# Attention pipeline re-scheduled: the routing group choice moves to a later step, with instruction order changed on four engines and the waits for the shared PSUM tiles rewritten

A Trainium2 kernel in raw Bass, reviewed for correctness before it was run.

## The reference

~~~python
import numpy as np
import jax
import jax.numpy as jnp
def _softmax(x, axis=-1):
    return jax.nn.softmax(x, axis=axis)
def _gelu(x):
    return jax.nn.gelu(x, approximate=True)
def _silu(x):
    return jax.nn.silu(x)
def _sigmoid(x):
    return jax.nn.sigmoid(x)
def _layernorm(x, axis=-1, eps=1e-05):
    m = jnp.mean(x, axis=axis, keepdims=True)
    v = jnp.var(x, axis=axis, keepdims=True)
    return (x - m) / jnp.sqrt(v + eps)
def _scatter_add(tgt, idx, src, axis=0):
    return tgt.at[idx].add(src)
def _segment_sum(src, seg, n):
    return jax.ops.segment_sum(src, seg, n)
kernel_name = 'mk_seq_preln_d1_jaxref_r8_1fc711'
def setup_inputs(seed: int=0):
    np.random.seed(seed)
    _w = jnp.asarray
    def _L0_attn_setup():
        import jax, jax.numpy as jnp
        import numpy as np
        B, S, D_MODEL, D_K = (4, 256, 128, 1)
        D_QKV = D_MODEL * D_K
        MASK_NEG = -9000000000000000.0
        def _scaled_dot_product_attention(q, k, v):
            d_k = k.shape[-1]
            scores = jnp.einsum('bqd,bkd->bqk', q, k) / jnp.sqrt(jnp.float32(d_k))
            scores = jnp.triu(scores, k=0)
            scores = jnp.where(scores == 0, MASK_NEG, scores)
            attn = jax.nn.softmax(scores, axis=-1)
            return jnp.einsum('bqk,bkd->bqd', attn, v)
        key = jax.random.key(seed)
        kx, kw = jax.random.split(key)
        x = jax.random.normal(kx, (B, S, D_MODEL), dtype=jnp.float32)
        W = jax.random.normal(kw, (D_MODEL, 3 * D_QKV), dtype=jnp.float32) * (1.0 / np.sqrt(D_MODEL))
        return {'x': x, 'W': W}
    _L0_attn_in = _L0_attn_setup()
    def _L0_ffn_setup():
        import jax, jax.numpy as jnp
        import numpy as np
        D_MODEL = 128
        FFN_DIM = 256
        NUM_EXPERTS = 8
        NUM_GROUPS = 4
        EXPERTS_PER_GROUP = NUM_EXPERTS // NUM_GROUPS
        TOP_K = 2
        GROUPS_TOP_K = 1
        EPS = 1e-09
        def _topk_normalized(scores, k):
            vals, idx = jax.lax.top_k(scores, k)
            vals = vals / (jnp.sum(vals, axis=-1, keepdims=True) + EPS)
            return (vals, idx)
        key = jax.random.key(seed)
        ks = jax.random.split(key, 6)
        B, S = (2, 128)
        x = jax.random.normal(ks[0], (B, S, D_MODEL), dtype=jnp.float32)
        sd = 0.02
        macro_w = jax.random.normal(ks[1], (D_MODEL, NUM_GROUPS), dtype=jnp.float32) * sd
        micro_w = jax.random.normal(ks[2], (NUM_GROUPS, D_MODEL, EXPERTS_PER_GROUP), dtype=jnp.float32) * sd
        gate_w = jax.random.normal(ks[3], (NUM_EXPERTS, D_MODEL, FFN_DIM), dtype=jnp.float32) * sd
        up_w = jax.random.normal(ks[4], (NUM_EXPERTS, D_MODEL, FFN_DIM), dtype=jnp.float32) * sd
        down_w = jax.random.normal(ks[5], (NUM_EXPERTS, FFN_DIM, D_MODEL), dtype=jnp.float32) * sd
        return {'x': x, 'macro_w': macro_w, 'micro_w': micro_w, 'gate_w': gate_w, 'up_w': up_w, 'down_w': down_w}
    _L0_ffn_in = _L0_ffn_setup()
    _d = {'L0_attn_x': _L0_attn_in['x'], 'L0_attn_W': _L0_attn_in['W'], 'L0_ffn_macro_w': _L0_ffn_in['macro_w'], 'L0_ffn_micro_w': _L0_ffn_in['micro_w'], 'L0_ffn_gate_w': _L0_ffn_in['gate_w'], 'L0_ffn_up_w': _L0_ffn_in['up_w'], 'L0_ffn_down_w': _L0_ffn_in['down_w']}
    _x0 = _d['L0_attn_x']
    _d['L0_attn_x'] = jax.random.normal(jax.random.fold_in(jax.random.key(seed), 1), (16, 512, 128), dtype=_x0.dtype)
    del _x0
    return _d
def reference(L0_attn_x, L0_attn_W, L0_ffn_macro_w, L0_ffn_micro_w, L0_ffn_gate_w, L0_ffn_up_w, L0_ffn_down_w):
    def _L0_attn_ref(x, W):
        import jax, jax.numpy as jnp
        import numpy as np
        B, S, D_MODEL, D_K = (4, 256, 128, 1)
        D_QKV = D_MODEL * D_K
        MASK_NEG = -9000000000000000.0
        def _scaled_dot_product_attention(q, k, v):
            d_k = k.shape[-1]
            scores = jnp.einsum('bqd,bkd->bqk', q, k) / jnp.sqrt(jnp.float32(d_k))
            scores = jnp.triu(scores, k=0)
            scores = jnp.where(scores == 0, MASK_NEG, scores)
            attn = jax.nn.softmax(scores, axis=-1)
            return jnp.einsum('bqk,bkd->bqd', attn, v)
        qkv = jnp.einsum('bsd,df->bsf', x, W)
        q, k, v = jnp.split(qkv, 3, axis=-1)
        return _scaled_dot_product_attention(q, k, v)
    def _L0_ffn_ref(x, macro_w, micro_w, gate_w, up_w, down_w):
        import jax, jax.numpy as jnp
        import numpy as np
        D_MODEL = 128
        FFN_DIM = 256
        NUM_EXPERTS = 8
        NUM_GROUPS = 4
        EXPERTS_PER_GROUP = NUM_EXPERTS // NUM_GROUPS
        TOP_K = 2
        GROUPS_TOP_K = 1
        EPS = 1e-09
        def _topk_normalized(scores, k):
            vals, idx = jax.lax.top_k(scores, k)
            vals = vals / (jnp.sum(vals, axis=-1, keepdims=True) + EPS)
            return (vals, idx)
        B, S, D = x.shape
        T = B * S
        xf = x.reshape(T, D)
        macro_scores = jax.nn.sigmoid(xf @ macro_w)
        mv, mi = _topk_normalized(macro_scores, GROUPS_TOP_K)
        macro_full = jnp.sum(jax.nn.one_hot(mi, NUM_GROUPS, dtype=xf.dtype) * mv[..., None], axis=1)
        micro_scores = jax.nn.sigmoid(jnp.einsum('td,gde->tge', xf, micro_w))
        uv, ui = _topk_normalized(micro_scores, TOP_K)
        micro_full = jnp.sum(jax.nn.one_hot(ui, EXPERTS_PER_GROUP, dtype=xf.dtype) * uv[..., None], axis=2)
        w = (macro_full[:, :, None] * micro_full).reshape(T, NUM_EXPERTS)
        gate = jax.nn.silu(jnp.einsum('td,edf->tef', xf, gate_w))
        up = jnp.einsum('td,edf->tef', xf, up_w)
        h = gate * up
        out = jnp.einsum('te,tef,efd->td', w, h, down_w)
        return out.reshape(B, S, D)
    x = L0_attn_x
    x = x + _L0_attn_ref(_layernorm(x, axis=-1), L0_attn_W)
    x = x + _L0_ffn_ref(_layernorm(x, axis=-1), L0_ffn_macro_w, L0_ffn_micro_w, L0_ffn_gate_w, L0_ffn_up_w, L0_ffn_down_w)
    return x
_drawn_inputs = setup_inputs
def setup_inputs(seed=0):
    import zlib
    import numpy as np
    out = dict(_drawn_inputs(seed))
    spreads = {}
    factors = {'L0_ffn_macro_w': 8.0,
     'L0_ffn_micro_w': 8.0,
     'L0_ffn_gate_w': 8.0,
     'L0_ffn_up_w': 8.0,
     'L0_ffn_down_w': 8.0}
    for name, (base, spread) in spreads.items():
        noise = np.random.default_rng([zlib.crc32(name.encode()), seed]).standard_normal(out[name].shape)
        drawn = base * np.exp(spread * noise) if base else spread * noise
        out[name] = jnp.asarray(drawn.astype(out[name].dtype))
    for name, factor in factors.items():
        out[name] = (out[name] * factor).astype(out[name].dtype)
    return out
~~~

## The kernel before

This version passed the check below.

Parts that the change does not touch are left out, as marked.

~~~python
import concourse.bass as bass
from concourse import mybir
from contextlib import ExitStack
F32 = mybir.dt.float32
F32R = mybir.dt.float32r
BF16 = mybir.dt.bfloat16
F16 = mybir.dt.float16
I32 = mybir.dt.int32
ALU = mybir.AluOpType
ACT = mybir.ActivationFunctionType
AX = mybir.AxisListType
P = 128
class Turn:
    def __init__(self, ring, trip, off):
        self.ring, self.trip, self.off = ring, trip, off
        self.buf = off % ring
        self.number = off if isinstance(trip, int) else ring * trip + off
        self.round = off // ring if isinstance(trip, int) else trip + off // ring
    def __add__(self, d):
        return Turn(self.ring, self.trip, self.off + d)
    def __sub__(self, d):
        return self + -d
# ... lines 23 to 26 left out
def preln_attention_moe_kernel(nc, x_d, w_d, macro_d, micro_d, gate_d, up_d, down_d, out_d):
    B, S, D = x_d.shape
    NT = S // P
    T = B * S
    G, _, EPG = micro_d.shape
    F = gate_d.shape[2]
    EF = EPG * F
    NC = EF // P
    NL = G + G * EPG
    SCALE = 1.0 / float(D) ** 0.5
    MASKED = -2.0 ** 53
    ALL_MASKED = 1e14
    LN_EPS, TOP_EPS = 1e-5, 1e-9
    WIDTH = [S - P * i for i in range(NT)]
    OFF = [sum(WIDTH[:i]) for i in range(NT)]
    SW = sum(WIDTH)
    NEGMEAN, RSTD, WGT, TOKEN, RW = D, D + 1, D + 2, D + 4, D + 8
    REGION = T + P
    SLOTS = T // P + G - 1
    ROWS = G * REGION + (G - 1) * P
    R1 = 3
    R2 = 8
    STEPS = [list(range(-1, 6)), (2, 5), list(range(15, 20))]
    assert B == 16 and NT == 4 and R1 * 5 + 1 == B and SLOTS == 67
    scratch = nc.dram_tensor("sorted_rows", [ROWS, RW], F32).ap()
    ctx = ExitStack()
    with ctx:
        def sb(name, shape, dt=F32):
            return ctx.enter_context(nc.sbuf_tensor(name, shape, dt))
        def sem(name):
            return ctx.enter_context(nc.semaphore(name))
# ... lines 58 to 149 left out
        bank = [ctx.enter_context(nc.psum_tensor(f"bank{i}", [P, 512], F32)) for i in range(8)]
# ... lines 151 to 189 left out
        vt_ready = sem("vt_ready")
        vt_done = sem("vt_done")
        o_ready = sem("o_ready")
        masked_found = sem("masked_found")
# ... lines 194 to 198 left out
        log_ready = sem("log_ready")
        exp_done = sem("exp_done")
        route = sem("route")
        counted = sem("counted")
        pos_ready = sem("pos_ready")
        place_step = sem("place_step")
        end_ready = sem("end_ready")
        table = sem("table")
# ... lines 207 to 224 left out
        N_CONST = 9
        LN1, RES, X1, LN2, ROUTE, COUNT, RSTD1, RSTD2 = 4, 2, 14, 4, 15, 3, 4, 3
        TABLE = 12
# ... lines 228 to 252 left out
        def _(sp):
            def load_x(n):
                if n.has(R1):
                    sp.wait_ge(ln1_norm, (n - R1).count(LN1, LN1))
                sp.dma_start(xin[n.buf][:, :, :], x_v[bass.ds(n.number, 1), :, :, :].rearrange("b p i d -> (b p) i d")
                             if not isinstance(n.trip, int) else x_v[n.off]).then_inc(x_in[n.buf], 16)
            def load_res(n):
                if n.has(R1):
                    sp.wait_ge(resid_step, (n - R1).count(RES, RES))
                sp.dma_start(xres[n.buf][:, :, :], x_v[bass.ds(n.number, 1), :, :, :].rearrange("b p i d -> (b p) i d")
                             if not isinstance(n.trip, int) else x_v[n.off]).then_inc(res_in[n.buf], 16)
            load_x(Turn(R1, 0, 0))
            load_x(Turn(R1, 0, 1))
# ... lines 266 to 304 left out
        def _(pool):
# ... lines 306 to 352 left out
                pool.wait_ge(x1_step, n.count(X1, X1))
                if n.has(1):
                    pool.wait_ge(rstd2, n.count(RSTD2, 0))
                end_waits(pool)
                nc.gpsimd.tensor_scalar(vareps2[:, :], meanvar2[:, :, 1], LN_EPS, None, ALU.add).then_inc(rstd2, 1)
                nc.gpsimd.tensor_scalar(row[n.buf][:, :, NEGMEAN], meanvar2[:, :, 0], -1.0, None, ALU.mult).then_inc(rstd2, 1)
                pool.wait_ge(rstd2, n.count(RSTD2, 1))
                nc.gpsimd.tensor_tensor(row[n.buf][:, :, RSTD], vareps2[:, :], halfneg[:, :], ALU.pow).then_inc(rstd2, 1)
            def scatter(n):
                pool.wait_ge(place_step, n.count(2, 2))
                pool.wait_ge(route, n.count(ROUTE, ROUTE))
                pool.wait_ge(tokens_noted, n.count(1, 1))
                pool.wait_ge(rstd2, n.count(RSTD2, RSTD2))
                end_waits(pool)
                for i in range(NT):
                    nc.gpsimd.indirect_dma_start(
                        out=scratch, out_offset=bass.IndirectOffsetOnAxis(ap=place[n.buf][:, i:i + 1], axis=0),
                        in_=row[n.buf][:, i, :], in_offset=None).then_inc(scattered[n.buf], 16)
            def residual(n):
                pool.wait_ge(masked_found, n.count(1, 1))
                pool.wait_ge(vt_done, n.count(1, 1))
                if n.has(R1):
                    pool.wait_ge(x1_step, (n - R1).count(X1, X1))
                nc.gpsimd.tensor_tensor(resid[n.buf][:, :, :], vtot[n.buf][:, None, :].to_broadcast([P, NT, D]),
                                        u512[n.buf][:, :, None].to_broadcast([P, NT, D]), ALU.mult).then_inc(resid_step, 1)
                pool.wait_ge(res_in[n.buf], n.round * 16 + 16)
                pool.wait_ge(resid_step, n.count(RES, 1))
                nc.gpsimd.tensor_tensor(resid[n.buf][:, :, :], resid[n.buf][:, :, :], xres[n.buf][:, :, :],
                                        ALU.add).then_inc(resid_step, 1)
            def count(n):
                pool.wait_ge(route, n.count(ROUTE, 7))
                pk = pick[n.buf]
                nc.gpsimd.tensor_tensor(pairs[:, :, :], pk[:, 0:2, :], pk[:, 2:4, :], ALU.add).then_inc(counted, 1)
                pool.wait_ge(counted, n.count(COUNT, 1))
                nc.gpsimd.tensor_tensor(four[:, :], pairs[:, 0, :], pairs[:, 1, :], ALU.add).then_inc(counted, 1)
                pool.wait_ge(counted, n.count(COUNT, 2))
                nc.gpsimd.tensor_tensor(carry[(n + 1).buf][:, :], carry[n.buf][:, :], four[:, :], ALU.add).then_inc(counted, 1)
            def token_numbers(n):
                if n.has(R1):
                    pool.wait_ge(scattered[n.buf], (n - R1).round * 16 * NT + 16 * NT)
                end_waits(pool)
                ids = row[n.buf][:, :, TOKEN].bitcast(I32)
                nc.gpsimd.tensor_scalar(ids, ids, float(R1 * S), None, ALU.add).then_inc(tokens_noted, 1)
            def step(k):
                if live(k, 3):
                    deviations2(k - 3)
                if live(k, 4):
                    count(k - 4)
                if live(k, 2):
                    residual(k - 2)
                if live(k, -1):
                    deviations1(k + 1)
                if live(k, 4):
                    scatter(k - 4)
                if live(k, 2):
                    token_numbers(k - 2)
            attention_steps(pool, step)
            def normalise(s):
                pool.wait_ge(rows_in[s.buf], s.round * 16 + 16)
                if s.has(R2):
                    pool.wait_ge(yT_ready, (s - R2).count(1, 1))
                end_waits(pool)
                rt = rowin[s.buf]
                nc.gpsimd.tensor_scalar(yn[s.buf][:, :], rt[:, 0:D], rt[:, NEGMEAN:NEGMEAN + 1], rt[:, RSTD:RSTD + 1],
                                        ALU.add, ALU.mult).then_inc(yn_done, 1)
            def send(s):
                pool.wait_ge(out_done, s.count(1, 1))
                end_waits(pool)
                nc.gpsimd.indirect_dma_start(
                    out=out_d.rearrange("b s d -> (b s) d"),
                    out_offset=bass.IndirectOffsetOnAxis(ap=rowin[s.buf][:, TOKEN:TOKEN + 1].bitcast(I32), axis=0),
                    in_=outb[s.buf][:, :], in_offset=None, bounds_check=T - 1, oob_is_err=False
                ).then_inc(out_sent[s.buf], 16)
            AHEAD = R2 // 2
            for s in range(AHEAD):
                normalise(Turn(R2, 0, s))
            for s in range(AHEAD):
                normalise(Turn(R2, 0, s + AHEAD))
                send(Turn(R2, 0, s))
            with pool.Fori(0, 7) as trip:
                for r in range(R2):
                    normalise(Turn(R2, trip, R2 + r))
                    send(Turn(R2, trip, AHEAD + r))
            for s in range(7 * R2 + AHEAD, SLOTS):
                if s + AHEAD < SLOTS:
                    normalise(Turn(R2, 0, s + AHEAD))
                send(Turn(R2, 0, s))
            for r in range(R2):
                pool.wait_ge(out_sent[r], 16 * ((SLOTS - 1 - r) // R2 + 1))
        @block.scalar
        def _(act):
            act.dma_start(wqkv[:, :], w_d).then_inc(w_in, 16)
            act.dma_start(wrout[:, 0:G], macro_d).then_inc(r_in, 16)
            act.dma_start(wrout[:, G:NL].rearrange("p (g e) -> p g e", e=EPG),
                          micro_d.rearrange("g p e -> p g e")).then_inc(r_in, 16)
            for v, dst in enumerate((wqT, wkT)):
                act.wait_ge(wT_ready, 1)
                nc.scalar.activation(dst[:, :], ps_z[:, v * D:(v + 1) * D], ACT.Copy).then_inc(wT_done, 1)
            act.wait_ge(wqk_ready, 1)
            nc.scalar.activation(wqk[:, :], ps_s[0][:, 0:D], ACT.Copy).then_inc(wqk_done, 1)
# ... lines 453 to 457 left out
            def copy_probsT(n, m):
                act.wait_ge(pT_ready, n.count(NT, m + 1))
                w = S - m * P
                nc.scalar.activation(probsT[m][:, 0:w], ps_pt[m % 2][:, 0:w], ACT.Copy).then_inc(pT_done, 1)
            def copy_x2T(n):
                act.wait_ge(x2T_ready, n.count(1, 1))
                nc.scalar.activation(x2T[:, :], ps_tr[:, :], ACT.Copy).then_inc(x2T_done, 1)
            def exp_logits(n):
                act.wait_ge(log_ready, n.count(1, 1))
                if n.has(1):
                    act.wait_ge(route, (n - 1).count(ROUTE, 1))
                nc.scalar.activation(elog[:, :, :], ps_log, ACT.Exp, scale=-1.0).then_inc(exp_done, 1)
            def copy_zT(n):
                act.wait_ge(z_ready, n.count(1, 1))
                nc.scalar.activation(zT[:, :], ps_z[:, :], ACT.Copy).then_inc(z_done, 1)
            def copy_xT(n):
                act.wait_ge(xT_ready, n.count(1, 1))
                nc.scalar.activation(xnT[n.buf][:, :], ps_tr[:, :], ACT.Copy,
                                     accum_out=xsum[n.buf][:, :]).then_inc(xT_done, 1)
            def copy_vtot(n):
                act.wait_ge(vt_ready, n.count(1, 1))
                if n.has(R1):
                    act.wait_ge(resid_step, (n - R1).count(RES, RES))
                nc.scalar.activation(vtot[n.buf][:, :], ps_vtot, ACT.Copy).then_inc(vt_done, 1)
            def upper_weights(g):
                act.wait_ge(e_in[g], 16 * 3)
                nc.scalar.activation(wguh[:, g, :], wgu[:, g, :], ACT.Copy).then_inc(wh_done, 1)
                nc.scalar.activation(wds[:, g, :, 0, :], wd[:, g, :, :], ACT.Copy).then_inc(wh_done, 1)
            def norm1(n):
                act.wait_ge(rstd1, n.count(RSTD1, RSTD1))
                if n.has(R1):
                    act.wait_ge(z_ready, (n - R1).count(1, 1))
                for i in range(NT):
                    nc.scalar.activation(xn[n.buf][:, i, :], xin[n.buf][:, i, :], ACT.Identity,
                                         bias=norm1s[n.buf][:, i, 0:1], scale=norm1s[n.buf][:, i, 1:2]).then_inc(ln1_norm, 1)
            def copy_q(n):
                act.wait_ge(q_ready, n.count(1, 1))
                nc.scalar.activation(qT[n.buf][:, :], ps_o[:, :], ACT.Copy).then_inc(q_done, 1)
            def step(k):
                if isinstance(k.trip, int) and k.off == 0:
                    upper_weights(0)
                if isinstance(k.trip, int) and k.off == B + 2:
                    upper_weights(2)
                    upper_weights(3)
                if live(k, 2):
                    copy_probsT(k - 2, 0)
                    copy_probsT(k - 2, 1)
                    copy_probsT(k - 2, 2)
                if live(k, 1):
                    softmax_exp(k - 1, 0)
                if live(k, 2):
                    copy_probsT(k - 2, 3)
                if live(k, 3):
                    copy_x2T(k - 3)
                if live(k, 2):
                    copy_zT(k - 2)
                if live(k, 0):
                    norm1(k)
                if live(k, 1):
                    softmax_exp(k - 1, 1)
                    softmax_exp(k - 1, 2)
                if live(k, 3):
                    exp_logits(k - 3)
                if live(k, 0):
                    copy_xT(k)
                if live(k, 1):
                    softmax_exp(k - 1, 3)
                    copy_vtot(k - 1)
                if live(k, 0):
                    copy_q(k)
                if isinstance(k.trip, int) and k.off == 0:
                    upper_weights(1)
            attention_steps(act, step)
            act.wait_ge(consts, N_CONST)
            nc.scalar.activation(silu_first[:, :], ones[:, 0:1], ACT.Silu)
            def step2(s):
                if slot_live(s, -1):
                    n = s + 1
                    act.wait_ge(yT_ready, n.count(1, 1))
                    if n.has(2):
                        act.wait_ge(u_ready, (n - 2).count(1, 1))
                    nc.scalar.activation(yh[n.buf % 2][:, :], ps_y[:, 0:P], ACT.Copy).then_inc(yh_done, 1)
                if slot_live(s, 0):
                    act.wait_ge(g_ready, s.count(1, 1))
                    if s.has(2):
                        act.wait_ge(h_done, (s - 2).count(EPG, EPG))
                    nc.scalar.activation(act_g[s.buf % 2][:, :], ps_g[s.buf % 2][:, :], ACT.Silu).then_inc(silu_done, 1)
                if slot_live(s, 1):
                    n = s - 1
                    act.wait_ge(hT_ready, n.count(1, 1))
                    if n.has(2):
                        act.wait_ge(y_ready, (n - 2).count(1, 1))
                    nc.scalar.activation(hh[n.buf % 2][:, :], ps_ht[:, :], ACT.Copy).then_inc(hh_done, 1)
            expert_steps(act, step2)
        @block.vector
        def _(dve):
            def place_rows(n):
                dve.wait_ge(pos_ready, n.count(1, 1))
                nc.vector.tensor_tensor(posm[:, :, :], ps_pos, pick[n.buf][:, :, :], ALU.mult).then_inc(place_step, 1)
                yield
                dve.wait_ge(place_step, n.count(2, 1))
                with nc.allow_low_precision(reason="whole numbers below 2**24, summed in float32"):
                    nc.vector.tensor_reduce(out=place[n.buf][:, :], in_=posm[:, :, :], op=ALU.add,
                                            axis=AX.X).then_inc(place_step, 1)
                yield
            def mask_scores(n, i):
                dve.wait_ge(s_ready, n.count(NT, i + 1))
                w = WIDTH[i]
                nc.vector.tensor_scalar(zmask[i % 2][:, 0:w], ps_s[i % 2][:, 0:w], 0.0, MASKED, ALU.is_equal,
                                        ALU.mult).then_inc(zero_found, 1)
                yield
                dve.wait_ge(zero_found, n.count(NT, i + 1))
                if n.has(1) or i >= 2:
                    dve.wait_ge(p_done, n.count(NT, i - 1))
                end_waits(dve)
                nc.vector.tensor_tensor_reduce(out=negs[i % 2][:, 0:w], in0=ps_s[i % 2][:, 0:w],
                                               in1=zmask[i % 2][:, 0:w], scale=-SCALE, scalar=3.0e38,
                                               op0=ALU.add, op1=ALU.min,
                                               accum_out=negmax[n.buf][:, i:i + 1]).then_inc(s_masked, 1)
                yield
            def find_masked(n):
                dve.wait_ge(s_masked, n.count(NT, NT))
                if n.has(R1):
# ... lines 581 to 583 left out
                yield
            def stats1(n):
                dve.wait_ge(x_in[n.buf], n.round * 16 + 16)
                if n.has(1):
# ... lines 588 to 598 left out
            def norm2(n):
# ... lines 600 to 602 left out
                for i in range(NT):
                    nc.vector.tensor_scalar(xn2[n.buf][:, i, :], row[n.buf][:, i, 0:D], row[n.buf][:, i, NEGMEAN:NEGMEAN + 1],
                                            row[n.buf][:, i, RSTD:RSTD + 1], ALU.add, ALU.mult).then_inc(ln2_norm, 1)
                    yield
            def new_x(n):
                dve.wait_ge(p_done, n.count(NT, NT))
                nc.vector.reciprocal(rsum[:, :], psums[n.buf][:, :]).then_inc(x1_step, 1)
# ... lines 610 to 635 left out
            def routed(n, done):
                dve.wait_ge(route, n.count(ROUTE, done))
            def pick_group(n):
                def after(done):
                    routed(n, done)
                dve.wait_ge(exp_done, n.count(1, 1))
                nc.vector.tensor_scalar(elog1[:, :, :], elog[:, :, :], 1.0, None, ALU.add).then_inc(route, 1)
                yield
# ... lines 644 to 654 left out
                nc.vector.tensor_tensor(rank[:, :, :], istop[:, :, :], prefer[:, :, :], ALU.mult).then_inc(route, 1)
                yield
                after(5)
                nc.vector.tensor_reduce(out=toprank[:, :], in_=rank[:, :, :], op=ALU.max, axis=AX.X).then_inc(route, 1)
                yield
                after(6)
                nc.vector.tensor_tensor(pick[n.buf][:, :, :], rank[:, :, :],
                                        toprank[:, :, None].to_broadcast([P, NT, G]), ALU.is_equal).then_inc(route, 1)
                yield
            def pick_experts(n):
                def after(done):
                    routed(n, done)
                after(7)
                nc.vector.tensor_tensor(micro[:, :, :, :], sig[:, :, G:NL].rearrange("p i (g e) -> p i g e", e=EPG),
                                        pick[n.buf][:, :, :, None].to_broadcast([P, NT, G, EPG]),
                                        ALU.mult).then_inc(route, 1)
                nc.vector.tensor_scalar(tope[:, :], top[:, :], TOP_EPS, None, ALU.add).then_inc(route, 1)
                yield
                after(9)
                nc.vector.tensor_reduce(out=msel[:, :, :], in_=micro[:, :, :, :].rearrange("p i g e -> p i e g"),
                                        op=ALU.add, axis=AX.X).then_inc(route, 1)
                yield
                after(10)
                nc.vector.tensor_tensor(msum[:, :], msel[:, :, 0], msel[:, :, 1], ALU.add).then_inc(route, 1)
                yield
                after(11)
                nc.vector.scalar_tensor_tensor(out=wden[:, :], in0=msum[:, :], scalar=TOP_EPS, in1=tope[:, :],
                                               op0=ALU.add, op1=ALU.mult).then_inc(route, 1)
                yield
                after(12)
                nc.vector.reciprocal(wrec[:, :], wden[:, :]).then_inc(route, 1)
                yield
                after(13)
                nc.vector.tensor_tensor(wtop[:, :], wrec[:, :], top[:, :], ALU.mult).then_inc(route, 1)
                yield
                after(14)
                nc.vector.tensor_tensor(row[n.buf][:, :, WGT:WGT + EPG], msel[:, :, :],
                                        wtop[:, :, None].to_broadcast([P, NT, EPG]), ALU.mult).then_inc(route, 1)
                yield
            def lower_weights(g):
                dve.wait_ge(wh_done, 2 * g + 1)
                nc.vector.tensor_tensor(wgul[:, g, :], wgu[:, g, :], wguh[:, g, :].bitcast(F32),
                                        ALU.subtract).then_inc(wl_done, 1)
                dve.wait_ge(wh_done, 2 * g + 2)
                nc.vector.tensor_tensor(wds[:, g, :, 1, :], wd[:, g, :, :], wds[:, g, :, 0, :].bitcast(F32),
                                        ALU.subtract).then_inc(wl_done, 1)
            ORDER = "s w s w s w s w 0 w p w 0 w p m m m m e s s s s 1 1 2 x x 2 x x x x 3 r x r x 3 r x r x x x r x x r u r"
            def step(k):
                kinds = {"p": (4, lambda: place_rows(k - 4)), "m": (3, lambda: norm2(k - 3)),
                         "u": (1, lambda: find_masked(k - 1)), "s": (-1, lambda: stats1(k + 1)), "r": (3, lambda: pick_group(k - 3)), "w": (4, lambda: pick_experts(k - 4)), "x": (2, lambda: new_x(k - 2))}
                for i in range(NT):
                    kinds[str(i)] = (1, lambda i=i: mask_scores(k - 1, i))
                going = {c: make() for c, (late, make) in kinds.items() if live(k, late)}
                for c in ORDER.split():
                    if c in going:
                        next(going[c], None)
                    if c == "e" and isinstance(k.trip, int) and k.off == B + 2:
                        lower_weights(2)
                        lower_weights(3)
                if isinstance(k.trip, int) and k.off == 0:
                    lower_weights(0)
                    lower_weights(1)
            dve.wait_ge(consts, N_CONST)
            attention_steps(dve, step)
            def after(done):
                dve.wait_ge(table, done)
            dve.wait_ge(end_ready, 1)
            nc.vector.tensor_copy(padat[:, :], ps_end[0:1, :]).then_inc(table, 1)
            nc.vector.tensor_copy(ends[:, :], ps_end[0:1, :]).then_inc(table, 1)
            after(2)
            nc.vector.tensor_tensor(tilehit[:, :, :], tileat[:, :, :], ends[:, :, None].to_broadcast([1, G, T // P]),
                                    ALU.is_lt).then_inc(table, 1)
            after(3)
            nc.vector.tensor_reduce(out=tiles[:, :], in_=tilehit[:, :, :], op=ALU.add, axis=AX.X).then_inc(table, 1)
            after(4)
            nc.vector.tensor_scalar(skip[:, :], tiles[:, :], -float(P), float(REGION), ALU.mult, ALU.add).then_inc(table, 1)
            nc.vector.tensor_tensor_scan(out=tcum[:, :], data0=ones[0:1, 0:G], data1=tiles[:, :], initial=0.0,
                                         op0=ALU.mult, op1=ALU.add).then_inc(table, 1)
            after(6)
            nc.vector.tensor_tensor(past[:, :, :], slotno[:, :, :], tcum[:, :, None].to_broadcast([1, G, SLOTS]),
                                    ALU.is_ge).then_inc(table, 1)
            after(7)
            nc.vector.tensor_tensor(pastskip[:, :, :], past[:, :, :], skip[:, :, None].to_broadcast([1, G, SLOTS]),
                                    ALU.mult).then_inc(table, 1)
            nc.vector.tensor_reduce(out=grp_f[:, :], in_=past[:, :, :].rearrange("p g s -> p s g"), op=ALU.add,
                                    axis=AX.X).then_inc(table, 1)
            after(9)
            nc.vector.tensor_scalar(slot_group[:, :], grp_f[:, :], float(G - 1), None, ALU.min).then_inc(table, 1)
            nc.vector.tensor_reduce(out=rowsum[:, :], in_=pastskip[:, :, :].rearrange("p g s -> p s g"), op=ALU.add,
                                    axis=AX.X).then_inc(table, 1)
            after(11)
            nc.vector.scalar_tensor_tensor(out=slot_row[:, :], in0=slotno[:, 0, :], scalar=float(P), in1=rowsum[:, :],
                                           op0=ALU.mult, op1=ALU.add).then_inc(table, 1)
            def step2(s):
                if slot_live(s, -1):
                    n = s + 1
# ... lines 751 to 778 left out
        def _(pe):
# ... lines 780 to 786 left out
            pe.wait_ge(r_in, 32)
            def positions(n):
                pe.wait_ge(route, n.count(ROUTE, 7))
                if n.has(1):
                    pe.wait_ge(counted, (n - 1).count(COUNT, COUNT))
                if live(n, -2):
                    pe.wait_ge(vt_done, (n + 2).count(1, 1))
                pk = pick[n.buf]
                nc.tensor.matmul(ps_pos, before[:, :], pk[:, :, :], start=True, stop=False)
                nc.tensor.matmul(ps_pos, ones[:, :], carry[n.buf][:, None, :].to_broadcast([P, NT, G]),
                                 start=False, stop=False)
                for i in range(NT - 1):
                    last = nc.tensor.matmul(ps_pos[:, i + 1:NT, :], ones[:, :],
                                            pk[:, i:i + 1, :].to_broadcast([P, NT - 1 - i, G]),
                                            start=False, stop=i == NT - 2)
                last.then_inc(pos_ready, 1)
            def scores(n, i):
                pe.wait_ge(q_done, n.count(1, 1))
                if n.has(1) or i >= 2:
                    pe.wait_ge(s_masked, n.count(NT, i - 1))
                nc.tensor.matmul(ps_s[i % 2][:, 0:WIDTH[i]], qT[n.buf][:, i * P:(i + 1) * P],
                                 xnT[n.buf][:, i * P:S], start=True, stop=False)
                nc.tensor.matmul(ps_s[i % 2][:, 0:P], identb[:, :], trineg[:, :],
                                 start=False, stop=True).then_inc(s_ready, 1)
            def transpose_probs(n, m):
                pe.wait_ge(p_done, n.count(NT, NT))
                if n.has(1) or m >= 2:
                    pe.wait_ge(pT_done, n.count(NT, m - 1))
                j = NT - 1 - m
                for i in range(j + 1):
                    at = OFF[i] + (j - i) * P
                    last = nc.tensor.transpose(ps_pt[m % 2][:, i * P:(i + 1) * P], probs[n.buf][:, at:at + P], ident[:, :])
                last.then_inc(pT_ready, 1)
            def weigh(n, m):
                pe.wait_ge(pT_done, n.count(NT, m + 1))
                if m == 0 and n.has(1):
                    pe.wait_ge(z_done, n.count(1, 0))
                j = NT - 1 - m
                mm = nc.tensor.matmul(ps_z[:, 0:(j + 1) * P], xn[n.buf][:, j, :], probsT[m][:, 0:(j + 1) * P],
                                      start=m == 0, stop=m == NT - 1)
                if m == NT - 1:
                    mm.then_inc(z_ready, 1)
            def transpose_x2(n):
                pe.wait_ge(ln2_norm, n.count(LN2, LN2))
                if live(n, -2):
                    pe.wait_ge(xT_done, (n + 2).count(1, 1))
                elif n.has(1):
                    pe.wait_ge(x2T_done, n.count(1, 0))
                for i in range(NT):
                    last = nc.tensor.transpose(ps_tr[:, i * P:(i + 1) * P], xn2[n.buf][:, i, :], ident[:, :])
                last.then_inc(x2T_ready, 1)
            def logits(n):
                pe.wait_ge(x2T_done, n.count(1, 1))
                if n.has(1):
                    pe.wait_ge(place_step, (n - 1).count(2, 1))
                else:
                    pe.wait_ge(vt_done, (n + 1).count(1, 1))
                for i in range(NT):
                    last = nc.tensor.matmul(ps_log[:, i, :], x2T[:, i * P:(i + 1) * P], wrout[:, :],
                                            start=True, stop=True)
                last.then_inc(log_ready, 1)
            def transpose_x(n):
                pe.wait_ge(ln1_norm, n.count(LN1, LN1))
                if n.has(3):
                    pe.wait_ge(x2T_done, (n - 3).count(1, 1))
                elif n.has(1):
                    pe.wait_ge(xT_done, n.count(1, 0))
                for i in range(NT):
                    last = nc.tensor.transpose(ps_tr[:, i * P:(i + 1) * P], xn[n.buf][:, i, :], ident[:, :])
                last.then_inc(xT_ready, 1)
            def queries(n):
                pe.wait_ge(xT_done, n.count(1, 1))
                if n.has(2):
                    pe.wait_ge(x1_step, (n - 2).count(X1, 2 + NT))
                elif n.has(1):
                    pe.wait_ge(q_done, n.count(1, 0))
                nc.tensor.matmul(ps_o[:, :], wqk[:, :], xnT[n.buf][:, :], start=True, stop=True).then_inc(q_ready, 1)
            def value_total(n):
                if n.has(2):
                    pe.wait_ge(exp_done, (n - 2).count(1, 1))
                nc.tensor.matmul(ps_vtot, xsum[n.buf][:, 0:1].to_broadcast([P, P]), wqkv[:, 2 * D:3 * D],
                                 start=True, stop=True).then_inc(vt_ready, 1)
            def attend(n):
                pe.wait_ge(z_done, n.count(1, 1))
                if live(n, -1):
                    pe.wait_ge(q_done, (n + 1).count(1, 1))
                else:
                    pe.wait_ge(x1_step, (n - 1).count(X1, 2 + NT))
                for i in range(NT):
                    last = nc.tensor.matmul(ps_o[:, i * D:(i + 1) * D], zT[:, i * P:(i + 1) * P],
                                            wqkv[:, 2 * D:3 * D], start=True, stop=True)
                last.then_inc(o_ready, 1)
            def step(k):
                if live(k, 2):
                    transpose_probs(k - 2, 0)
                if live(k, 1):
                    scores(k - 1, 0)
                if live(k, 4):
                    positions(k - 4)
                if live(k, 2):
                    transpose_probs(k - 2, 1)
                    weigh(k - 2, 0)
                    transpose_probs(k - 2, 2)
                    transpose_probs(k - 2, 3)
                    weigh(k - 2, 1)
                if live(k, 1):
                    scores(k - 1, 1)
                if live(k, 2):
                    weigh(k - 2, 2)
                    weigh(k - 2, 3)
                if live(k, 3):
                    transpose_x2(k - 3)
                if live(k, 1):
                    scores(k - 1, 2)
                if live(k, 2):
                    attend(k - 2)
                if live(k, 3):
                    logits(k - 3)
                if live(k, 0):
                    transpose_x(k)
                if live(k, 1):
                    scores(k - 1, 3)
                    value_total(k - 1)
                if live(k, 0):
                    queries(k)
            attention_steps(pe, step)
            pe.wait_ge(counted, B * COUNT)
            pe.wait_ge(place_step, 2 * B)
            nc.tensor.matmul(ps_end, ones[:, :], carry[B % R1][:, :], start=True, stop=True).then_inc(end_ready, 1)
            pe.wait_ge(wl_done, 2 * G)
            pe.wait_ge(table, TABLE)
            def group_of(s):
                return pe.value_load(slot_group[0:1, bass.ds(s.number, 1)], min_val=0, max_val=G - 1)
            def split_matmul(out, hi, lo, whi, wlo, start, stop):
                nc.tensor.matmul(out, hi, whi, start=start, stop=False)
                nc.tensor.matmul(out, hi, wlo, start=False, stop=False)
                return nc.tensor.matmul(out, lo, whi, start=False, stop=stop)
            loaded = {}
            def step2(s):
                if slot_live(s, 0):
                    g = loaded[isinstance(s.trip, int), s.off] = group_of(s)
                if slot_live(s, -1):
                    n = s + 1
                    pe.wait_ge(yn_done, n.count(1, 1))
                    if n.has(1):
                        pe.wait_ge(yl_done, n.count(1, 0))
                    nc.tensor.transpose(ps_y[:, 0:P], yn[n.buf][:, :], ident[:, :]).then_inc(yT_ready, 1)
                if slot_live(s, 0):
                    b = s.buf % 2
                    pe.wait_ge(yl_done, s.count(1, 1))
                    if s.has(2):
                        pe.wait_ge(silu_done, (s - 2).count(1, 1))
                    split_matmul(ps_g[b][:, :], yh[b][:, :], yl[b][:, :],
                                 wguh[:, bass.ds(g, 1), 0:EF].rearrange("p g f -> p (g f)"),
                                 wgul[:, bass.ds(g, 1), 0:EF].rearrange("p g f -> p (g f)"),
                                 True, True).then_inc(g_ready, 1)
                if slot_live(s, 2):
                    here = isinstance(s.trip, int), s.off - 2
                    gd = loaded[here] if here in loaded else group_of(s - 2)
                if slot_live(s, 1):
                    n = s - 1
                    pe.wait_ge(h_done, n.count(EPG, EPG))
                    if n.has(1):
                        pe.wait_ge(hl_done, n.count(1, 0))
                    for c in range(NC):
                        last = nc.tensor.transpose(ps_ht[:, c * P:(c + 1) * P], hid[n.buf % 2][:, c * P:(c + 1) * P],
                                                   ident[:, :])
                    last.then_inc(hT_ready, 1)
                if slot_live(s, 0):
                    if s.has(2):
# ... lines 957 to 976 left out
_INS = ['L0_attn_x', 'L0_attn_W', 'L0_ffn_macro_w', 'L0_ffn_micro_w', 'L0_ffn_gate_w', 'L0_ffn_up_w', 'L0_ffn_down_w']
_OUTS = [((16, 512, 128), 'float32')]
def kernel(**inputs):
# ... lines 980 to 985 left out
    for name in _INS:
        a = _np.ascontiguousarray(inputs[name])
        arrays[f"in_{name}_dram"] = a
        args.append(nc.dram_tensor(f"in_{name}_dram", a.shape, _mybir.dt.from_np(a.dtype), kind="ExternalInput").ap())
    for i, (shape, dtype) in enumerate(_OUTS):
        dt = _mybir.dt.from_np(_np.dtype(dtype))
        args.append(nc.dram_tensor(f"out_{i}_dram", shape, dt, kind="ExternalOutput").ap())
# ... lines 993 to 997 left out
~~~

## The change

The change re-orders one software-pipeline step so that no engine waits long on another. The group choice `pick_group` moves one step later, to the head of the Vector engine's step, and the logits and their exponentials move near the end of the TensorE and ScalarE steps. The small PSUM tiles `ps_pos`, `ps_vtot` and `ps_log` are now filled in that order, so the waits in `logits` and `value_total` are rewritten to match. On the Pool engine, `count` moves behind the layer-norm work because its input now arrives later.

~~~diff
--- before.py
+++ after.py
@@ -395,15 +395,14 @@
                 nc.gpsimd.tensor_scalar(ids, ids, float(R1 * S), None, ALU.add).then_inc(tokens_noted, 1)
             def step(k):
                 if live(k, 3):
                     deviations2(k - 3)
-                if live(k, 4):
-                    count(k - 4)
                 if live(k, 2):
                     residual(k - 2)
                 if live(k, -1):
                     deviations1(k + 1)
                 if live(k, 4):
+                    count(k - 4)
                     scatter(k - 4)
                 if live(k, 2):
                     token_numbers(k - 2)
             attention_steps(pool, step)
@@ -506,26 +505,26 @@
                 if live(k, 1):
                     softmax_exp(k - 1, 0)
                 if live(k, 2):
                     copy_probsT(k - 2, 3)
-                if live(k, 3):
-                    copy_x2T(k - 3)
-                if live(k, 2):
                     copy_zT(k - 2)
                 if live(k, 0):
                     norm1(k)
                 if live(k, 1):
                     softmax_exp(k - 1, 1)
+                if live(k, 3):
+                    copy_x2T(k - 3)
+                if live(k, 1):
                     softmax_exp(k - 1, 2)
-                if live(k, 3):
-                    exp_logits(k - 3)
                 if live(k, 0):
                     copy_xT(k)
                 if live(k, 1):
+                    copy_vtot(k - 1)
                     softmax_exp(k - 1, 3)
-                    copy_vtot(k - 1)
                 if live(k, 0):
                     copy_q(k)
+                if live(k, 3):
+                    exp_logits(k - 3)
                 if isinstance(k.trip, int) and k.off == 0:
                     upper_weights(1)
             attention_steps(act, step)
             act.wait_ge(consts, N_CONST)
@@ -697,12 +696,12 @@
                                         ALU.subtract).then_inc(wl_done, 1)
                 dve.wait_ge(wh_done, 2 * g + 2)
                 nc.vector.tensor_tensor(wds[:, g, :, 1, :], wd[:, g, :, :], wds[:, g, :, 0, :].bitcast(F32),
                                         ALU.subtract).then_inc(wl_done, 1)
-            ORDER = "s w s w s w s w 0 w p w 0 w p m m m m e s s s s 1 1 2 x x 2 x x x x 3 r x r x 3 r x r x x x r x x r u r"
+            ORDER = "r s r s r s r s r 0 r s s 0 r s s w m w m w m w m e 1 w p 1 w p 2 w x x 2 x x x x 3 x x 3 x x u x x x x"
             def step(k):
                 kinds = {"p": (4, lambda: place_rows(k - 4)), "m": (3, lambda: norm2(k - 3)),
-                         "u": (1, lambda: find_masked(k - 1)), "s": (-1, lambda: stats1(k + 1)), "r": (3, lambda: pick_group(k - 3)), "w": (4, lambda: pick_experts(k - 4)), "x": (2, lambda: new_x(k - 2))}
+                         "u": (1, lambda: find_masked(k - 1)), "s": (-1, lambda: stats1(k + 1)), "r": (4, lambda: pick_group(k - 4)), "w": (4, lambda: pick_experts(k - 4)), "x": (2, lambda: new_x(k - 2))}
                 for i in range(NT):
                     kinds[str(i)] = (1, lambda i=i: mask_scores(k - 1, i))
                 going = {c: make() for c, (late, make) in kinds.items() if live(k, late)}
                 for c in ORDER.split():
@@ -836,12 +835,12 @@
                     last = nc.tensor.transpose(ps_tr[:, i * P:(i + 1) * P], xn2[n.buf][:, i, :], ident[:, :])
                 last.then_inc(x2T_ready, 1)
             def logits(n):
                 pe.wait_ge(x2T_done, n.count(1, 1))
-                if n.has(1):
+                if live(n, -2):
+                    pe.wait_ge(vt_done, (n + 2).count(1, 1))
+                else:
                     pe.wait_ge(place_step, (n - 1).count(2, 1))
-                else:
-                    pe.wait_ge(vt_done, (n + 1).count(1, 1))
                 for i in range(NT):
                     last = nc.tensor.matmul(ps_log[:, i, :], x2T[:, i * P:(i + 1) * P], wrout[:, :],
                                             start=True, stop=True)
                 last.then_inc(log_ready, 1)
@@ -861,10 +860,10 @@
                 elif n.has(1):
                     pe.wait_ge(q_done, n.count(1, 0))
                 nc.tensor.matmul(ps_o[:, :], wqk[:, :], xnT[n.buf][:, :], start=True, stop=True).then_inc(q_ready, 1)
             def value_total(n):
-                if n.has(2):
-                    pe.wait_ge(exp_done, (n - 2).count(1, 1))
+                if n.has(3):
+                    pe.wait_ge(place_step, (n - 3).count(2, 1))
                 nc.tensor.matmul(ps_vtot, xsum[n.buf][:, 0:1].to_broadcast([P, P]), wqkv[:, 2 * D:3 * D],
                                  start=True, stop=True).then_inc(vt_ready, 1)
             def attend(n):
                 pe.wait_ge(z_done, n.count(1, 1))
@@ -880,34 +879,34 @@
                 if live(k, 2):
                     transpose_probs(k - 2, 0)
                 if live(k, 1):
                     scores(k - 1, 0)
-                if live(k, 4):
-                    positions(k - 4)
                 if live(k, 2):
                     transpose_probs(k - 2, 1)
                     weigh(k - 2, 0)
                     transpose_probs(k - 2, 2)
                     transpose_probs(k - 2, 3)
                     weigh(k - 2, 1)
+                if live(k, 4):
+                    positions(k - 4)
                 if live(k, 1):
                     scores(k - 1, 1)
                 if live(k, 2):
                     weigh(k - 2, 2)
                     weigh(k - 2, 3)
-                if live(k, 3):
-                    transpose_x2(k - 3)
                 if live(k, 1):
                     scores(k - 1, 2)
                 if live(k, 2):
                     attend(k - 2)
                 if live(k, 3):
-                    logits(k - 3)
-                if live(k, 0):
-                    transpose_x(k)
+                    transpose_x2(k - 3)
                 if live(k, 1):
                     scores(k - 1, 3)
                     value_total(k - 1)
+                if live(k, 0):
+                    transpose_x(k)
+                if live(k, 3):
+                    logits(k - 3)
                 if live(k, 0):
                     queries(k)
             attention_steps(pe, step)
             pe.wait_ge(counted, B * COUNT)
~~~

## The check

The check is the build for the chip, then a run in the instruction-level simulator with its race detector on. The run must end, and the outputs must be finite and agree with the reference within bounds. The ways it can end:

A. it passes
B. a data race: two accesses to the same memory (SBUF, PSUM or DRAM) that nothing orders, a PSUM bank conflict among them
C. a semaphore race: a wait that different increments can meet, or an increment or clear that is not ordered with a wait and can change what the wait sees
D. deadlock or hang: instructions wait on each other for ever, whether the build finds the cycle, the simulator stops, or the run times out
E. NaN or inf turns up in an output or on the way
F. wrong values: finite, but they differ from the reference by more than the check allows
G. a read of memory that was never written or still holds another tile's data, or an access out of bounds
H. the build refuses the kernel: no space, an operand or instruction that the hardware rules do not allow, or a check of the builder such as low-precision accumulation
I. the chip stops the program with an error

## The review, before the run

**The small PSUM tiles carry the most risk.** Their allocation is not shown, so `ps_pos`, `ps_vtot` and `ps_log` are assumed to share a bank. TensorE's step k now writes positions(k-4), value_total(k-1), logits(k-3).
- value_total(k-1) waits `place_step, (n - 3).count(2, 1)`, which is the Vector read of positions(k-4).
- logits(k-3) waits `vt_done, (n + 2).count(1, 1)`, which is batch k-1 and was written just before.
- positions(k-3), one step on, waits `route` 7 of its own batch. That count follows `exp_done`, so the logits have been read.

Edges:
- value_total(1) and (2) have no wait. The previous reader is copy_vtot(n-1). ScalarE runs it before copy_q(n), and `scores(n, 0)` has already waited for that `q_done`. The old code relied on the same chain for n=1.
- logits(0) at k=3 waits vt_done(2), and value_total(3) at k=4 waits place_step(0).
- logits(13) at k=16 waits vt_done(15). logits(14) and (15) take the `else` branch and wait place_step(13) and (14), the positions of their own step.

**Generator counts in `ORDER`.** New totals are r 7, w 7, s 8, m 4, p 2, x 14, u 1 and each digit 2. They equal the old totals, so no generator is cut short.

**`route` counts.** There are 7 increments from pick_group(n) and then 8 from pick_experts(n). All r now precede all w of the same batch, and the next batch starts one step later, so 15n+done stays monotone. `sig` and `top` are rewritten only after `route` has passed every read. `exp_logits` still waits for the read of `elog`.

**Same-engine hazards hidden by the old interleaving.** At k=-1 the old code ran all eight s back to back, at k=2 it ran new_x with no r between, and at k=18 it ran r alone. Each sequence therefore orders itself.

**Deadlock.** Following step k:
- The first r needs exp_done(k-4), the last ScalarE item of step k-1. That needs logits(k-4), vt_done(k-2) and place_step(k-5), all in step k-1.
- positions(k-4) needs the seventh r, which sits behind mask 0. Mask 0 needs scores(k-1,0), issued earlier on TensorE, and a `p_done` count from step k-1.
- copy_x2T(k-3) follows softmax_exp(k-1,1). TensorE reaches transpose_x2 after scores(k-1,2) and attend(k-2), whose waits are met by mask 0 and copy_zT.
- copy_xT(k) needs scores(k-1,3), hence mask 1, and value_total, hence the first p. Both come before on the Vector engine.
- copy_q(k) needs queries(k) behind logits(k-3), which needs copy_vtot(k-1). ScalarE now issues that earlier.
- Pool's count and scatter wait on r, w and p of the same step. The x operations need `residual`, which precedes them on Pool.
- At k=18, `lower_weights(2)` waits for ScalarE's step start, and no cycle passes through it.

**Buffer reuse.**
- `x2T`: logits(k-4) precedes transpose_x2(k-3) on TensorE, and copy_x2T waits for that transpose.
- `ps_tr`: `x2T_done` and `xT_done` still alternate.
- `pick`, ring of three: pick_group(n) follows place_rows(n-1). That needed positions(n-1), hence counted(n-2), so both readers of batch n-3 on other engines, positions and count, are finished.
- `carry`: positions(n) waits counted(n-1). The overwritten buffer was last read by positions(n-2), long since consumed.
- `row` and `place`: their reuse is unchanged, because scatter and new_x keep their steps.
- Pool's deviations1 no longer sits behind a `route` wait. `residual` still waits vt_done(k-2), which follows norm1(k-1).

**Loop trips.** Trips 2 to 4 cover k=6 to 14. The smallest batch for pick_group is 2, and value_total's n-3 is at least 2. No new wait value goes negative.

**Numerics, shapes, build.** Operands and instructions are unchanged. The positions accumulation group stays contiguous in its bank.

**Least trusted place:** the unguarded value_total(1) and (2), and the hidden waits in new_x, stats1 and the SP loads.

Chances: A 89%, B 4%, C 1%, D 3%, E 0.5%, F 1%, G 0.5%, H 0.5%, I 0.5%.

Forecast: A

## The result

The version passed the check.

## An earlier try

An earlier version of this change deadlocked:

~~~text
DeadlockException: Deadlock detected!
simulate(): machine quiescent with 23 timeline(s) still parked — deadlock:
  core 0 I-130: parked on SemWait { wait: SyncWait { sync_type: semaphore, id: 145, ant_name: Some("resid_step"), wait_mode: sem_ge_reg, wait_value: None, wait_reg: Some("SP_tmp_127") }, receive_overhead_ns: 0 }
  core 0 I-1550: parked on DeviceAcquire { device: Engine { engine: Activation, component: WAIT_STAGE }, role: OTHER, parts: DeviceParts { mask: 65535, mode: 0 } }
  core 0 I-1550: parked on SemWait { wait: SyncWait { sync_type: semaphore, id: 129, ant_name: Some("xT_ready"), wait_mode: sem_ge_imm, wait_value: Some(4), wait_reg: None }, receive_overhead_ns: 8 }
  core 0 I-1552: parked on DeviceAcquire { device: Engine { engine: Activation, component: WAIT_STAGE }, role: OTHER, parts: DeviceParts { mask: 65535, mode: 0 } }
  core 0 I-1554: parked on DeviceAcquire { device: Engine { engine: Activation, component: WAIT_STAGE }, role: OTHER, parts: DeviceParts { mask: 65535, mode: 0 } }
  core 0 I-1556: parked on DeviceAcquire { device: Engine { engine: Activation, component: WAIT_STAGE }, role: OTHER, parts: DeviceParts { mask: 65535, mode: 0 } }
[cut]
~~~

From that version to this one:

~~~diff
--- before.py
+++ after.py
@@ -830,22 +830,22 @@
                 if live(n, -2):
                     pe.wait_ge(xT_done, (n + 2).count(1, 1))
                 elif n.has(1):
                     pe.wait_ge(x2T_done, n.count(1, 0))
                 for i in range(NT):
                     last = nc.tensor.transpose(ps_tr[:, i * P:(i + 1) * P], xn2[n.buf][:, i, :], ident[:, :])
                 last.then_inc(x2T_ready, 1)
             def logits(n):
                 pe.wait_ge(x2T_done, n.count(1, 1))
-                if n.has(1):
+                if live(n, -2):
+                    pe.wait_ge(vt_done, (n + 2).count(1, 1))
+                else:
                     pe.wait_ge(place_step, (n - 1).count(2, 1))
-                else:
-                    pe.wait_ge(vt_done, (n + 1).count(1, 1))
                 for i in range(NT):
                     last = nc.tensor.matmul(ps_log[:, i, :], x2T[:, i * P:(i + 1) * P], wrout[:, :],
                                             start=True, stop=True)
                 last.then_inc(log_ready, 1)
             def transpose_x(n):
                 pe.wait_ge(ln1_norm, n.count(LN1, LN1))
                 if n.has(3):
                     pe.wait_ge(x2T_done, (n - 3).count(1, 1))
                 elif n.has(1):
@@ -855,20 +855,20 @@
                 last.then_inc(xT_ready, 1)
             def queries(n):
                 pe.wait_ge(xT_done, n.count(1, 1))
                 if n.has(2):
                     pe.wait_ge(x1_step, (n - 2).count(X1, 2 + NT))
                 elif n.has(1):
                     pe.wait_ge(q_done, n.count(1, 0))
                 nc.tensor.matmul(ps_o[:, :], wqk[:, :], xnT[n.buf][:, :], start=True, stop=True).then_inc(q_ready, 1)
             def value_total(n):
-                if n.has(2):
-                    pe.wait_ge(exp_done, (n - 2).count(1, 1))
+                if n.has(3):
+                    pe.wait_ge(place_step, (n - 3).count(2, 1))
                 nc.tensor.matmul(ps_vtot, xsum[n.buf][:, 0:1].to_broadcast([P, P]), wqkv[:, 2 * D:3 * D],
                                  start=True, stop=True).then_inc(vt_ready, 1)
             def attend(n):
                 pe.wait_ge(z_done, n.count(1, 1))
                 if live(n, -1):
                     pe.wait_ge(q_done, (n + 1).count(1, 1))
                 else:
                     pe.wait_ge(x1_step, (n - 1).count(X1, 2 + NT))
                 for i in range(NT):
~~~

## Which parts matter

Each of these was run through the same check:

- the change without its part at lines 399 to 406 (from `if live(k, 4):`) of the kernel before: passed the check
- the change without its part at lines 510 to 520 (from `if live(k, 3):`) of the kernel before: deadlocked ("DeadlockException: Deadlock detected! / simulate(): machine quiescent with 14 timeline(s) still parked — deadlock: /   core 0 I-130: parked on SemWait { wait: SyncWait { sync_type: semaphore, id: 145, ant_name: Some("resid_step"), wait_mode: sem_ge_reg, wait_value: None, wait_reg: Some("SP_tmp_127") }, receive_overhead_ns: 0 }")
- the change without its part at lines 840 to 866 (from `if n.has(1):`) of the kernel before: deadlocked ("DeadlockException: Deadlock detected! / simulate(): machine quiescent with 23 timeline(s) still parked — deadlock: /   core 0 I-130: parked on SemWait { wait: SyncWait { sync_type: semaphore, id: 145, ant_name: Some("resid_step"), wait_mode: sem_ge_reg, wait_value: None, wait_reg: Some("SP_tmp_127") }, receive_overhead_ns: 0 }")

## Why

The change re-sorts four in-order instruction streams, so the main risk is a wait on work that the waiting engine itself issues later. Read from the code, the two leave-out versions that deadlocked both contain this kind of cycle.

**The wait in `value_total`.** On the Tensor engine the new step places `value_total(k - 1)` before `logits(k - 3)`. The old wait was `pe.wait_ge(exp_done, (n - 2).count(1, 1))`. With n = k-1 it asks for the exponential of batch k-3, which needs that later `logits(k - 3)`. The engine would wait for its own later instruction.

The earlier try kept the old waits under the new order and deadlocked. The first batch with `n.has(2)` is 2, so the stop falls in step 3, at `value_total(2)` ahead of `logits(0)`. `transpose_x(3)` also stands behind it. The Scalar engine is then parked in `copy_xT(3)`, the fourth `xT_ready` increment, which is the printed `wait_value: Some(4)`. `copy_vtot(2)` never runs, so `residual(2)` never runs. That fits the Sync engine's parked `resid_step` wait, although its loop is not shown. Leaving out lines 840 to 866 gives the same count of 23 parked timelines.

The new wait, `pe.wait_ge(place_step, (n - 3).count(2, 1))`, asks for the first `p` of batch k-4. That `p` needs `positions(k - 4)`, which stands earlier in the same Tensor step.

**The Scalar engine's order.** On the Tensor engine `attend(k - 2)` now precedes `transpose_x2(k - 3)`, and it waits `z_done` of batch k-2. The new Scalar order issues `copy_zT(k - 2)` first and `copy_x2T(k - 3)` after `softmax_exp(k - 1, 1)`.

With lines 510 to 520 left out, `copy_x2T` stands before `copy_zT`. `copy_x2T(0)` in step 3 then waits for `transpose_x2(0)`. That stands behind `attend(1)`, which waits for `copy_zT(1)`, which stands behind `copy_x2T(0)`. That run deadlocked. Its printed line shows only the Sync engine, so this cycle is read from the code.

The old place of `exp_logits(k - 3)` holds a second cycle. It would wait for `logits(k - 3)`, which waits `vt_done` of batch k-1, and `copy_vtot(k - 1)` would come later on the Scalar engine. That cycle was not run by itself.

**The small PSUM tiles.** The Tensor order per step is `positions`, `value_total`, `logits`. Each waits for the reader of the one before:
- `place_step` precedes `value_total`.
- `pe.wait_ge(vt_done, (n + 2).count(1, 1))` precedes `logits`.
- `route` 7, which follows `exp_done`, precedes the next `positions`.

For batches 14 and 15 no `value_total` is left. The `else` branch waits for the first `p`, the read of the `positions` of the same step. `value_total(1)` and `value_total(2)` have no wait of their own. They lean on `scores(n, 0)`, which waits for `copy_q(n)`, issued after `copy_vtot(n - 1)`.

**Vector engine.** `pick_group(k - 4)` completes its seven `route` increments before `pick_experts(k - 4)` adds its eight, now within one step. `exp_logits(k - 3)` waits for the first `r` of batch k-4, in the same step, before it overwrites `elog`.

**Pool.** The move of `count` is not needed for correctness, because the run without it passed. `count(k - 4)` needs the last `r`, and every `r` precedes every `x` on the Vector engine. A late `residual` therefore closes no cycle.

**What stays open.** No run separates the `logits` wait from the `value_total` wait. The allocation of the three small tiles is not shown, so whether the old `logits` wait alone would have raced is not settled. No timing is shown.

## On a chip

The Trainium skill's page "PSUM — Partial Sum Buffer" says that two engines on one bank and quadrant at the same moment raise an error and damage data, so on a chip, if the small tiles share a bank, their order rests on these semaphores and on each engine's own order. `value_total(1)` and `value_total(2)` rely on the `copy_q` increment also covering the earlier `copy_vtot` read. The code shows only the issue order of those two, and no chip run is shown.

## The review in hindsight

The forecast was right, and the deadlock walk decided it. Two of its steps carry the weight. "TensorE reaches transpose_x2 after scores(k-1,2) and attend(k-2), whose waits are met by mask 0 and copy_zT" rules out the cycle that the code shows for the run without lines 510 to 520. "ScalarE now issues that earlier", said of `copy_vtot(k-1)` ahead of `copy_q(k)`, also rules out the second cycle through `logits`, since `exp_logits` now stands after `copy_q`.

The review also named the first `p` as the source of `value_total`'s wait and placed it earlier on the Vector engine, which is part of why the new wait closes no cycle.

One thing is left unsaid. It walks the new waits for cycles but does not say why the old ones had to go. The old `exp_done` wait would have blocked the Tensor engine on its own later `logits`, and that self-wait is what the earlier try hit. The omission did not affect the forecast.

## What to carry to other kernels

When instructions move within an engine's step, substitute the batch index into every wait and check that its producer does not stand behind the waiter on the same engine, directly or through other engines. A wait that was correct under the old order can become a wait on the engine's own future, as `exp_done` did in `value_total`. Moves on two engines can depend on each other: here the Scalar engine's order had to follow the Tensor engine's, while the Pool move could be dropped.
